# A change to a kernel

A Trainium2 kernel in Tile. Each change is traced through the code before it is run; then its result is given, and at the end why.

## The reference

~~~python
import numpy as np
import jax
import jax.numpy as jnp
def _softmax(x, axis=-1):
    return jax.nn.softmax(x, axis=axis)
def _gelu(x):
    return jax.nn.gelu(x, approximate=True)
def _silu(x):
    return jax.nn.silu(x)
def _sigmoid(x):
    return jax.nn.sigmoid(x)
def _layernorm(x, axis=-1, eps=1e-5):
    m = jnp.mean(x, axis=axis, keepdims=True)
    v = jnp.var(x, axis=axis, keepdims=True)
    return (x - m) / jnp.sqrt(v + eps)
def _scatter_add(tgt, idx, src, axis=0):
    return tgt.at[idx].add(src)
def _segment_sum(src, seg, n):
    return jax.ops.segment_sum(src, seg, n)
kernel_name = 'mk_adj_preln_d2_adj_512_650f68'
def setup_inputs(seed: int = 0):
    np.random.seed(seed)
    _w = jnp.asarray
    def _rec_inputs():
        import jax
        import jax.numpy as jnp
        _gk = jax.random.key(seed)
        x = -0.0005207 + 1.001 * jax.random.normal(jax.random.fold_in(_gk, 1), (2708, 512), jnp.float32)
        _w = (1.0 + jnp.arange(2708, dtype=jnp.float32)) ** -0.5
        _w = _w / _w.mean()
        _pij = jnp.clip(0.00590842 * _w[:, None] * _w[None, :], 0.0, 1.0)
        _a = jax.random.uniform(jax.random.fold_in(_gk, 2), (2708, 2708)) < _pij
        _af = _a.astype(jnp.float32)
        adj = _af
        return x, adj
    x, adj = _rec_inputs()
    def _L0_gnn_setup():
        import jax, jax.numpy as jnp
        import numpy as np
        NEG_INF = -10000000000.0
        LEAKY_ALPHA = 0.2
        key = jax.random.key(seed)
        k1, k2, k3, k4, k5 = jax.random.split(key, 5)
        N, F, H, D = (4096, 512, 8, 64)
        X = jax.random.normal(k1, (N, F), dtype=jnp.float32)
        A = jax.random.randint(k2, (N, N), 0, 2).astype(jnp.float32)
        W = jax.random.normal(k3, (H, F, D), dtype=jnp.float32) * (1.0 / np.sqrt(F))
        b = jnp.zeros((H, D), dtype=jnp.float32)
        a_self = jax.random.normal(k4, (H, D), dtype=jnp.float32) * (1.0 / np.sqrt(D))
        a_neigh = jax.random.normal(k5, (H, D), dtype=jnp.float32) * (1.0 / np.sqrt(D))
        return {'X': X, 'A': A, 'W': W, 'b': b, 'a_self': a_self, 'a_neigh': a_neigh}
    _L0_gnn_all = _L0_gnn_setup()
    _L0_gnn_in = {k: v for k, v in _L0_gnn_all.items() if k in ('W', 'b', 'a_self', 'a_neigh', )}
    del _L0_gnn_all
    def _L1_gnn_setup():
        import jax, jax.numpy as jnp
        import numpy as np
        N, D_IN, D_ATTN, STEPS, P_NUC, TAU = (4096, 512, 64, 2, 0.9, 1.0)
        LN_EPS = 1e-05
        def _xavier(key, shape):
            fan_in, fan_out = (shape[-2], shape[-1])
            lim = np.sqrt(6.0 / (fan_in + fan_out))
            return jax.random.uniform(key, shape, jnp.float32, -lim, lim)
        def _adj_from_feats(Xa, W1, W2, W3):
            Q = Xa @ W1
            K = Xa @ W3
            logits = Q @ W2 @ K.T / TAU
            idx = jnp.argsort(-logits, axis=1)
            vals = jnp.take_along_axis(logits, idx, axis=1)
            csum = jnp.cumsum(jax.nn.softmax(vals, axis=1), axis=1)
            k_i = jnp.sum(csum < P_NUC, axis=1) + 1
            ranks = jnp.arange(logits.shape[1])[None, :]
            keep_sorted = ranks < k_i[:, None]
            inv = jnp.argsort(idx, axis=1)
            keep = jnp.take_along_axis(keep_sorted, inv, axis=1)
            masked = jnp.where(keep, logits, -jnp.inf)
            return jax.nn.softmax(masked, axis=1)
        key = jax.random.key(seed)
        ks = jax.random.split(key, 9)
        return {'X': jax.random.normal(ks[0], (N, D_IN), jnp.float32), 'S': jax.random.uniform(ks[1], (N, N), jnp.float32), 'W1': _xavier(ks[2], (D_IN, D_ATTN)), 'W2': _xavier(ks[3], (D_ATTN, D_ATTN)), 'W3': _xavier(ks[4], (D_IN, D_ATTN)), 'U1': _xavier(ks[5], (STEPS, D_IN, D_IN)), 'U2': _xavier(ks[6], (STEPS, D_IN, D_IN)), 'U3': _xavier(ks[7], (STEPS, D_IN, D_IN)), 'gamma': jnp.ones((D_IN,), jnp.float32), 'beta': jnp.zeros((D_IN,), jnp.float32)}
    _L1_gnn_all = _L1_gnn_setup()
    _L1_gnn_in = {k: v for k, v in _L1_gnn_all.items() if k in ('W1', 'W2', 'W3', 'U1', 'U2', 'U3', 'gamma', 'beta', )}
    del _L1_gnn_all
    return {
        "x": x,
        "adj": adj,
        "L0_gnn_W": _L0_gnn_in["W"],
        "L0_gnn_b": _L0_gnn_in["b"],
        "L0_gnn_a_self": _L0_gnn_in["a_self"],
        "L0_gnn_a_neigh": _L0_gnn_in["a_neigh"],
        "L1_gnn_W1": _L1_gnn_in["W1"],
        "L1_gnn_W2": _L1_gnn_in["W2"],
        "L1_gnn_W3": _L1_gnn_in["W3"],
        "L1_gnn_U1": _L1_gnn_in["U1"],
        "L1_gnn_U2": _L1_gnn_in["U2"],
        "L1_gnn_U3": _L1_gnn_in["U3"],
        "L1_gnn_gamma": _L1_gnn_in["gamma"],
        "L1_gnn_beta": _L1_gnn_in["beta"],
    }
def reference(x, adj, L0_gnn_W, L0_gnn_b, L0_gnn_a_self, L0_gnn_a_neigh, L1_gnn_W1, L1_gnn_W2, L1_gnn_W3, L1_gnn_U1, L1_gnn_U2, L1_gnn_U3, L1_gnn_gamma, L1_gnn_beta):
    import jax
    import jax.numpy as jnp
    def _L0_gnn_ref(X, A, W, b, a_self, a_neigh):
        import jax, jax.numpy as jnp
        import numpy as np
        NEG_INF = -10000000000.0
        LEAKY_ALPHA = 0.2
        feats = jnp.einsum('nf,hfd->hnd', X, W)
        e_self = jnp.einsum('hnd,hd->hn', feats, a_self)
        e_neigh = jnp.einsum('hnd,hd->hn', feats, a_neigh)
        dense = e_self[:, :, None] + e_neigh[:, None, :]
        dense = jnp.where(dense >= 0, dense, LEAKY_ALPHA * dense)
        mask = NEG_INF * (1.0 - A)
        dense = dense + mask[None, :, :]
        attn = jax.nn.softmax(dense, axis=-1)
        out = jnp.einsum('hnm,hmd->hnd', attn, feats) + b[:, None, :]
        H, N, D = out.shape
        out = jnp.transpose(out, (1, 0, 2)).reshape(N, H * D)
        return jax.nn.relu(out)
    def _L1_gnn_ref(X, S, W1, W2, W3, U1, U2, U3, gamma, beta):
        import jax, jax.numpy as jnp
        import numpy as np
        N, D_IN, D_ATTN, STEPS, P_NUC, TAU = (4096, 512, 64, 2, 0.9, 1.0)
        LN_EPS = 1e-05
        def _xavier(key, shape):
            fan_in, fan_out = (shape[-2], shape[-1])
            lim = np.sqrt(6.0 / (fan_in + fan_out))
            return jax.random.uniform(key, shape, jnp.float32, -lim, lim)
        def _adj_from_feats(Xa, W1, W2, W3):
            Q = Xa @ W1
            K = Xa @ W3
            logits = Q @ W2 @ K.T / TAU
            idx = jnp.argsort(-logits, axis=1)
            vals = jnp.take_along_axis(logits, idx, axis=1)
            csum = jnp.cumsum(jax.nn.softmax(vals, axis=1), axis=1)
            k_i = jnp.sum(csum < P_NUC, axis=1) + 1
            ranks = jnp.arange(logits.shape[1])[None, :]
            keep_sorted = ranks < k_i[:, None]
            inv = jnp.argsort(idx, axis=1)
            keep = jnp.take_along_axis(keep_sorted, inv, axis=1)
            masked = jnp.where(keep, logits, -jnp.inf)
            return jax.nn.softmax(masked, axis=1)
        n = X.shape[0]
        S = S + jnp.eye(n, dtype=X.dtype)
        Rf = S / jnp.clip(S.sum(axis=1, keepdims=True), 1e-12)
        Rb = S / jnp.clip(S.sum(axis=0), 1e-12)[:, None]
        Xf, Xb, Xa = (X, X, X)
        Z = jnp.zeros_like(X)
        for s in range(STEPS):
            A = _adj_from_feats(Xa, W1, W2, W3)
            Xf = Rf @ Xf
            Xb = Rb @ Xb
            Xa = A @ Xa
            Z = Z + (Xf @ U1[s] + Xb @ U2[s] + Xa @ U3[s])
        Y = X + Z
        mu = Y.mean(axis=-1, keepdims=True)
        var = Y.var(axis=-1, keepdims=True)
        return (Y - mu) / jnp.sqrt(var + LN_EPS) * gamma + beta
    h = jnp.maximum(_layernorm(x, axis=-1), 0.0)
    x = x + _L0_gnn_ref(h, adj, L0_gnn_W, L0_gnn_b, L0_gnn_a_self, L0_gnn_a_neigh)
    h = jnp.maximum(_layernorm(x, axis=-1), 0.0)
    x = x + _L1_gnn_ref(h, adj, L1_gnn_W1, L1_gnn_W2, L1_gnn_W3, L1_gnn_U1, L1_gnn_U2, L1_gnn_U3, L1_gnn_gamma, L1_gnn_beta)
    return x
~~~

## The kernel

This version passes the check below.

~~~python
from contextlib import ExitStack
import concourse.bass as bass
import concourse.tile as tile
from concourse import mybir
from concourse.masks import make_identity
from concourse._compat import with_exitstack
F32 = mybir.dt.float32
BF16 = mybir.dt.bfloat16
AF = mybir.ActivationFunctionType
OP = mybir.AluOpType
AX = mybir.AxisListType
PSUM = bass.MemoryType.PSUM
DRAM = bass.MemoryType.DRAM
P = 128
NEG_INF = -10000000000.0
LEAKY_ALPHA = 0.2
LN_EPS = 1e-5
P_NUC = 0.9
SEARCH_LOG2 = 4
SEARCH_STEPS = 24
@with_exitstack
def kernel_body(
    ctx: ExitStack,
    tc: tile.TileContext,
    x: bass.AP,
    adj: bass.AP,
    adj_t: bass.AP,
    w_gat: bass.AP,
    b_gat: bass.AP,
    a_self: bass.AP,
    a_neigh: bass.AP,
    w1: bass.AP,
    w2: bass.AP,
    w3: bass.AP,
    u1: bass.AP,
    u2: bass.AP,
    u3: bass.AP,
    gamma: bass.AP,
    beta: bass.AP,
    out: bass.AP,
):
    nc = tc.nc
    N, D = x.shape
    H, _, DH = w_gat.shape
    DA = w1.shape[1]
    STEPS = u1.shape[0]
    assert D == H * DH == 512 and STEPS == 2 and DA == 64
    KD = D // P
    NT = -(-N // P)
    rows = [min(P, N - i * P) for i in range(NT)]
    cols = [slice(i * P, i * P + rows[i]) for i in range(NT)]
    NFULL = N // P
    NCH = -(-N // 512)
    CW = -(-(-(-N // NCH)) // 4) * 4
    chunks = [(c, min(c + CW, N)) for c in range(0, N, CW)]
    TG = 4
    tgroups = [list(range(g, min(g + TG, NT))) for g in range(0, NT, TG)]
    SG = 6
    sgroups = [list(range(g, min(g + SG, NT))) for g in range(0, NT, SG)]
    dram = ctx.enter_context(tc.tile_pool(name="dram", bufs=1, space=DRAM))
    const = ctx.enter_context(tc.tile_pool(name="const", bufs=1))
    x1_d = dram.tile([N, D], F32, name="x1_d")
    y_d = dram.tile([N, D], F32, name="y_d")
    xf_d = dram.tile([N, D], F32, name="xf_d")
    xa_d = dram.tile([N, D], F32, name="xa_d")
    en_d = dram.tile([H, N], F32, name="en_d")
    ident = const.tile([P, P], F32, name="ident")
    make_identity(nc, ident)
    ones = const.tile([P, 1], F32, name="ones")
    nc.vector.memset(ones, 1.0)
    nhalf = const.tile([P, 1], F32, name="nhalf")
    nc.vector.memset(nhalf, -0.5)
    rsum = const.tile([P, NT], F32, name="rsum")
    csum = const.tile([P, NT], F32, name="csum")
    rinv = const.tile([P, NT], F32, name="rinv")
    cinv = const.tile([P, NT], F32, name="cinv")
    ratio = const.tile([P, NT], F32, name="ratio")
    kq_1 = const.tile([P, N], F32, name="kq_1")
    def row_bcast(ap, n):
        return bass.AP(tensor=ap.tensor, offset=ap.offset, ap=[[0, P], [1, n]])
    def layernorm(pool, src, dst, pr):
        st = pool.tile([P, 6], F32, name="ln_st")
        mv = pool.tile([P, 2], F32, name="ln_mv")
        rs = pool.tile([P, 1], F32, name="ln_rs")
        nc.vector.bn_stats(st[:pr], src)
        nc.vector.bn_aggr(mv[:pr], st[:pr])
        nc.gpsimd.tensor_scalar(rs[:pr], mv[:pr, 1:2], LN_EPS, None, op0=OP.add)
        nc.gpsimd.tensor_tensor(rs[:pr], rs[:pr], nhalf[:pr], OP.pow)
        nc.vector.tensor_scalar(dst, src, mv[:pr, 0:1], rs[:pr], op0=OP.subtract, op1=OP.mult)
    def transposed(pool, psum, src, pr, name):
        pt = psum.tile([P, KD, P], F32, name="tp")
        for k in range(KD):
            nc.tensor.transpose(pt[:, k, :pr], src[:pr, k * P:(k + 1) * P], ident[:pr, :pr])
        dst = pool.tile([P, KD, P], F32, name=name)
        nc.scalar.copy(dst[:, :, :pr], pt[:, :, :pr])
        return dst
    def transposed_group(pool, psum, src, grp, pr, engine):
        pt = psum.tile([P, TG, P], F32, name="tp")
        for i, c in enumerate(grp):
            nc.tensor.transpose(pt[:rows[c], i, :pr], src[:pr, cols[c]], ident[:pr, :pr])
        at = pool.tile([P, TG, P], F32, name="at")
        full = sum(rows[c] == P for c in grp)
        parts = [(P, 0, full)] if full else []
        if full < len(grp):
            parts.append((rows[grp[-1]], full, len(grp)))
        for r, i0, i1 in parts:
            engine(at[:r, i0:i1, :pr], pt[:r, i0:i1, :pr])
        return at
    with ExitStack() as l0:
        big = l0.enter_context(tc.tile_pool(name="l0", bufs=1))
        feats = big.tile([P, NT, D], F32, name="feats")
        es = big.tile([P, NT, H], F32, name="es")
        en_b = big.tile([P, H, N], F32, name="en_b")
        b_b = big.tile([P, D], F32, name="b_b")
        nc.sync.dma_start(out=b_b, in_=row_bcast(b_gat, D))
        with tc.tile_pool(name="l0w", bufs=1) as wp, tc.tile_pool(name="l0p", bufs=2) as pp, \
                tc.tile_pool(name="l0ps", bufs=2, space=PSUM) as ps:
            w_sb = wp.tile([P, KD, D], F32, name="w_sb")
            for k in range(KD):
                nc.sync.dma_start(
                    out=w_sb[:, k, :].rearrange("p (h d) -> p h d", h=H),
                    in_=w_gat[:, k * P:(k + 1) * P, :].rearrange("h p d -> p h d"),
                )
            as_b = wp.tile([P, D], F32, name="as_b")
            an_b = wp.tile([P, D], F32, name="an_b")
            nc.sync.dma_start(out=as_b, in_=row_bcast(a_self, D))
            nc.sync.dma_start(out=an_b, in_=row_bcast(a_neigh, D))
            en_t = wp.tile([H, N], F32, name="en_t")
            for t in range(NT):
                pr = rows[t]
                xt = pp.tile([P, D], F32, name="xt", bufs=3)
                nc.sync.dma_start(out=xt[:pr], in_=x[cols[t], :])
                h = pp.tile([P, D], F32, name="h")
                layernorm(pp, xt[:pr], h[:pr], pr)
                nc.gpsimd.tensor_scalar(h[:pr], h[:pr], 0.0, None, op0=OP.max)
                h_t = transposed(pp, ps, h, pr, "h_t")
                pf = ps.tile([P, D], F32, name="pf")
                for k in range(KD):
                    nc.tensor.matmul(pf[:pr], lhsT=h_t[:, k, :pr], rhs=w_sb[:, k, :],
                                     start=(k == 0), stop=(k == KD - 1))
                nc.scalar.copy(feats[:pr, t, :], pf[:pr])
                en = pp.tile([P, H], F32, name="en")
                for vec, dst in ((as_b, es[:pr, t, :]), (an_b, en[:pr])):
                    prod = pp.tile([P, D], F32, name="prod")
                    nc.vector.tensor_mul(prod[:pr], feats[:pr, t, :], vec[:pr])
                    nc.vector.tensor_reduce(dst, prod[:pr].rearrange("p (h d) -> p h d", h=H),
                                            axis=AX.X, op=OP.add)
                pe = ps.tile([P, P], F32, name="pe")
                nc.tensor.transpose(pe[:H, :pr], en[:pr], ident[:pr, :pr])
                nc.scalar.copy(en_t[:, cols[t]], pe[:H, :pr])
            nc.sync.dma_start(out=en_d, in_=en_t)
            for hd in range(H):
                nc.sync.dma_start(out=en_b[:, hd, :], in_=row_bcast(en_d[hd:hd + 1, :], N))
        adjp = l0.enter_context(tc.tile_pool(name="l0adj", bufs=2))
        work = l0.enter_context(tc.tile_pool(name="l0work", bufs=2))
        small = l0.enter_context(tc.tile_pool(name="l0small", bufs=3))
        ps_t = l0.enter_context(tc.tile_pool(name="l0pst", bufs=4, space=PSUM))
        ps_o = l0.enter_context(tc.tile_pool(name="l0pso", bufs=2, space=PSUM))
        ps_c = l0.enter_context(tc.tile_pool(name="l0psc", bufs=1, space=PSUM))
        pcs = ps_c.tile([P, NT], F32, name="pcs")
        for t in range(NT):
            pr = rows[t]
            mask = adjp.tile([P, N], F32, name="mask")
            nc.sync.dma_start(out=mask[:pr], in_=adj[cols[t], :])
            xt = work.tile([P, D], F32, name="xt0")
            nc.sync.dma_start(out=xt[:pr], in_=x[cols[t], :])
            nc.scalar.activation(mask[:pr], mask[:pr], AF.Copy, accum_out=rsum[:pr, t:t + 1])
            for j in range(NT):
                nc.tensor.matmul(pcs[:rows[j], j:j + 1], lhsT=mask[:pr, cols[j]], rhs=ones[:pr],
                                 start=(t == 0 and j == 0), stop=(t == NT - 1 and j == NT - 1),
                                 skip_group_check=True)
            nc.vector.tensor_scalar(mask[:pr], mask[:pr], 1.0, -NEG_INF, op0=OP.subtract, op1=OP.mult)
            den = small.tile([P, H], F32, name="den")
            po = ps_o.tile([P, D], F32, name="po")
            for hd in range(H):
                e = work.tile([P, N], F32, name="e")
                nc.scalar.activation(e[:pr], en_b[:pr, hd, :], AF.Identity, bias=es[:pr, t, hd:hd + 1])
                nc.vector.scalar_tensor_tensor(e[:pr], e[:pr], LEAKY_ALPHA, e[:pr],
                                               op0=OP.mult, op1=OP.max)
                mx = small.tile([P, 1], F32, name="mx")
                nc.vector.tensor_tensor_reduce(e[:pr], e[:pr], mask[:pr], 1.0, -3.0e38,
                                               OP.add, OP.max, accum_out=mx[:pr])
                nmx = small.tile([P, 1], F32, name="nmx")
                nc.gpsimd.tensor_scalar(nmx[:pr], mx[:pr], -1.0, None, op0=OP.mult)
                nc.scalar.activation(e[:pr], e[:pr], AF.Exp, bias=nmx[:pr],
                                     accum_out=den[:pr, hd:hd + 1])
                for g, grp in enumerate(tgroups):
                    at = transposed_group(small, ps_t, e, grp, pr,
                                          nc.vector.tensor_copy if g % 3 == 2 else nc.scalar.copy)
                    for i, c in enumerate(grp):
                        nc.tensor.matmul(po[:pr, hd * DH:(hd + 1) * DH], lhsT=at[:rows[c], i, :pr],
                                         rhs=feats[:rows[c], c, hd * DH:(hd + 1) * DH],
                                         start=(c == 0), stop=(c == NT - 1))
            rden = small.tile([P, H], F32, name="rden")
            nc.vector.reciprocal(rden[:pr], den[:pr])
            o = work.tile([P, D], F32, name="o")
            nc.vector.tensor_mul(o[:pr].rearrange("p (h d) -> p h d", h=H),
                                 po[:pr].rearrange("p (h d) -> p h d", h=H),
                                 rden[:pr].unsqueeze(2).to_broadcast([pr, H, DH]))
            nc.gpsimd.tensor_add(o[:pr], o[:pr], b_b[:pr])
            nc.vector.scalar_tensor_tensor(o[:pr], o[:pr], 0.0, xt[:pr], op0=OP.max, op1=OP.add)
            nc.gpsimd.dma_start(out=x1_d[cols[t], :], in_=o[:pr])
        if NFULL:
            nc.vector.tensor_copy(csum[:, :NFULL], pcs[:, :NFULL])
        if NFULL < NT:
            nc.vector.tensor_copy(csum[:rows[-1], NFULL:], pcs[:rows[-1], NFULL:])
    for r, c0, c1 in [(P, 0, NFULL), (rows[-1], NFULL, NT)]:
        if c0 == c1:
            continue
        s = (slice(0, r), slice(c0, c1))
        for v, inv in ((rsum, rinv), (csum, cinv)):
            nc.vector.tensor_scalar(v[s], v[s], 1.0, 1e-12, op0=OP.add, op1=OP.max)
            nc.vector.reciprocal(inv[s], v[s])
        nc.vector.tensor_mul(ratio[s], cinv[s], rsum[s])
    w1_sb = const.tile([P, KD, DA], F32, name="w1_sb")
    w3_sb = const.tile([P, KD, DA], F32, name="w3_sb")
    w2_sb = const.tile([DA, DA], F32, name="w2_sb")
    nc.sync.dma_start(out=w1_sb, in_=w1.rearrange("(k p) a -> p k a", p=P))
    nc.sync.dma_start(out=w3_sb, in_=w3.rearrange("(k p) a -> p k a", p=P))
    nc.sync.dma_start(out=w2_sb, in_=w2)
    def project(pool, psum, v_t, t, dst):
        pr = rows[t]
        pk = psum.tile([P, P], F32, name="tp")
        for k in range(KD):
            nc.tensor.matmul(pk[:DA, :pr], lhsT=w3_sb[:, k, :], rhs=v_t[:, k, :pr],
                             start=(k == 0), stop=(k == KD - 1))
        nc.scalar.copy(dst[:DA, cols[t]], pk[:DA, :pr])
        pq = psum.tile([P, P], F32, name="tp")
        for k in range(KD):
            nc.tensor.matmul(pq[:DA, :pr], lhsT=w1_sb[:, k, :], rhs=v_t[:, k, :pr],
                             start=(k == 0), stop=(k == KD - 1))
        q = pool.tile([DA, P], F32, name="q_t")
        nc.scalar.copy(q[:, :pr], pq[:DA, :pr])
        pq2 = psum.tile([P, P], F32, name="tp")
        nc.tensor.matmul(pq2[:DA, :pr], lhsT=w2_sb, rhs=q[:, :pr], start=True, stop=True)
        nc.scalar.copy(dst[DA:2 * DA, cols[t]], pq2[:DA, :pr])
    def nucleus(pools, t, kq_s):
        wide, small, ps_l = pools
        pr = rows[t]
        q = small.tile([DA, P], F32, name="q2")
        nc.scalar.copy(q[:, :pr], kq_s[DA:2 * DA, cols[t]])
        y = wide.tile([P, N], F32, name="y", bufs=wide_bufs["y"])
        for c0, c1 in chunks:
            pl = ps_l.tile([P, CW], F32, name="pl")
            nc.tensor.matmul(pl[:pr, :c1 - c0], lhsT=q[:, :pr], rhs=kq_s[:DA, c0:c1],
                             start=True, stop=True)
            nc.scalar.copy(y[:pr, c0:c1], pl[:pr, :c1 - c0])
        nmx = small.tile([P, 1], F32, name="nmx1")
        nc.vector.tensor_reduce(nmx[:pr], y[:pr], axis=AX.X, op=OP.max, negate=True)
        nc.scalar.activation(y[:pr], y[:pr], AF.Identity, bias=nmx[:pr])
        p = wide.tile([P, N + 1], F32, name="p", bufs=wide_bufs["p"])
        total = small.tile([P, 1], F32, name="total")
        nc.scalar.activation(p[:pr, :N], y[:pr], AF.Exp, accum_out=total[:pr])
        thr = small.tile([P, 1], F32, name="thr")
        nc.vector.tensor_scalar(thr[:pr], total[:pr], P_NUC, None, op0=OP.mult)
        mid = small.tile([P, 1], F32, name="mid")
        nc.vector.memset(mid[:pr], -(2.0 ** (SEARCH_LOG2 - 1)))
        mass = small.tile([P, 1], F32, name="mass")
        d = small.tile([P, 1], F32, name="d")
        for i in range(SEARCH_STEPS):
            junk = wide.tile([P, N], BF16, name="junk")
            nc.vector.scalar_tensor_tensor(junk[:pr], y[:pr], mid[:pr], p[:pr, :N],
                                           op0=OP.is_gt, op1=OP.mult, accum_out=mass[:pr])
            full = 2.0 ** (SEARCH_LOG2 - 1 - i)
            down = full if i == SEARCH_STEPS - 1 else full / 2
            nc.vector.tensor_scalar(d[:pr], mass[:pr], thr[:pr], full, op0=OP.is_ge, op1=OP.mult)
            nc.vector.scalar_tensor_tensor(mid[:pr], mid[:pr], down, d[:pr],
                                           op0=OP.subtract, op1=OP.add)
        hi = small.tile([P, 1], F32, name="hi")
        nc.vector.tensor_scalar(hi[:pr], mid[:pr], 2.0 ** (SEARCH_LOG2 - SEARCH_STEPS), None, op0=OP.add)
        keep = wide.tile([P, N], F32, name="keep", bufs=wide_bufs["keep"])
        above = small.tile([P, 1], F32, name="above")
        nc.vector.scalar_tensor_tensor(keep[:pr], y[:pr], hi[:pr], p[:pr, :N],
                                       op0=OP.is_gt, op1=OP.mult, accum_out=above[:pr])
        nc.vector.scalar_tensor_tensor(y[:pr], y[:pr], mid[:pr], p[:pr, :N], op0=OP.is_gt, op1=OP.mult)
        nc.gpsimd.tensor_sub(y[:pr], y[:pr], keep[:pr])
        nc.vector.tensor_copy(p[:pr, 0:1], above[:pr])
        nc.vector.tensor_tensor_scan(p[:pr, 1:N + 1], y[:pr], y[:pr], above[:pr], OP.add, OP.bypass)
        nc.vector.scalar_tensor_tensor(y[:pr], p[:pr, :N], thr[:pr], y[:pr], op0=OP.is_lt, op1=OP.mult)
        den = small.tile([P, 1], F32, name="den1")
        nc.vector.scalar_tensor_tensor(keep[:pr], keep[:pr], 1.0, y[:pr],
                                       op0=OP.mult, op1=OP.add, accum_out=den[:pr])
        rden = small.tile([P, 1], F32, name="rden1")
        nc.vector.reciprocal(rden[:pr], den[:pr])
        return keep, rden
    def load_adj(pool, grp, t):
        a = pool.tile([P, SG, P], F32, name="adj_c")
        full = sum(rows[c] == P for c in grp)
        if full:
            nc.sync.dma_start(
                out=a[:, :full, :rows[t]],
                in_=adj_t[grp[0] * P:(grp[0] + full) * P, cols[t]].rearrange("(c p) n -> p c n", p=P),
            )
        if full < len(grp):
            c = grp[-1]
            nc.sync.dma_start(out=a[:rows[c], full, :rows[t]], in_=adj_t[cols[c], cols[t]])
        return a
    for s in range(STEPS):
        last = s == STEPS - 1
        with ExitStack() as st:
            big = st.enter_context(tc.tile_pool(name=f"s{s}big", bufs=1))
            wide = st.enter_context(tc.tile_pool(name=f"s{s}wide", bufs=1))
            adjp = st.enter_context(tc.tile_pool(name=f"s{s}adj", bufs=2))
            work = st.enter_context(tc.tile_pool(name=f"s{s}work", bufs=1))
            trp = st.enter_context(tc.tile_pool(name=f"s{s}tr", bufs=2))
            small = st.enter_context(tc.tile_pool(name=f"s{s}small", bufs=2))
            ps_t = st.enter_context(tc.tile_pool(name=f"s{s}pst", bufs=2, space=PSUM))
            ps_l = st.enter_context(tc.tile_pool(name=f"s{s}psl", bufs=2, space=PSUM))
            ps_a = st.enter_context(tc.tile_pool(name=f"s{s}psa", bufs=1, space=PSUM))
            wide_bufs = {"y": 1, "p": 1, "keep": 1} if last else {"y": 2, "p": 2, "keep": 1}
            u_sb = big.tile([P, 3, KD, D], F32, name="u_sb")
            for i, u in enumerate((u1, u2, u3)):
                nc.sync.dma_start(out=u_sb[:, i], in_=u[s].rearrange("(k p) e -> p k e", p=P))
            va = big.tile([P, NT, D], F32, name="va")
            if not last:
                vf, kq_s = va, big.tile([P, N], F32, name="kq_0")
                for t in range(NT):
                    pr = rows[t]
                    x1 = work.tile([P, D], F32, name="x1", bufs=3)
                    nc.sync.dma_start(out=x1[:pr], in_=x1_d[cols[t], :])
                    layernorm(small, x1[:pr], va[:pr, t, :], pr)
                    nc.gpsimd.tensor_scalar(va[:pr, t, :], va[:pr, t, :], 0.0, None, op0=OP.max)
                    v_t = transposed(trp, ps_t, va[:, t, :], pr, "v_t")
                    project(small, ps_t, v_t, t, kq_s)
            else:
                kq_s = kq_1
                vf = big.tile([P, NT, D], F32, name="vf")
                for t in range(NT):
                    nc.sync.dma_start(out=vf[:rows[t], t, :], in_=xf_d[cols[t], :])
                    nc.sync.dma_start(out=va[:rows[t], t, :], in_=xa_d[cols[t], :])
                g_b = big.tile([P, D], F32, name="g_b")
                be_b = big.tile([P, D], F32, name="be_b")
                nc.sync.dma_start(out=g_b, in_=row_bcast(gamma, D))
                nc.sync.dma_start(out=be_b, in_=row_bcast(beta, D))
            for t in range(NT):
                pr = rows[t]
                keep, rden = nucleus((wide, small, ps_l), t, kq_s)
                pf = ps_a.tile([P, D], F32, name="pf")
                pb = ps_a.tile([P, D], F32, name="pb") if last else None
                for grp in sgroups:
                    a = load_adj(adjp, grp, t)
                    for i, c in enumerate(grp):
                        nc.tensor.matmul(pf[:pr], lhsT=a[:rows[c], i, :pr], rhs=vf[:rows[c], c, :],
                                         start=(c == 0), stop=(c == NT - 1))
                    if last:
                        ab = adjp.tile([P, SG, P], F32, name="adj_b")
                        full = sum(rows[c] == P for c in grp)
                        for r, i0, i1 in ((P, 0, full), (rows[grp[-1]], full, len(grp))):
                            if i0 < i1:
                                nc.gpsimd.tensor_mul(
                                    ab[:r, i0:i1, :pr], a[:r, i0:i1, :pr],
                                    ratio[:r, grp[i0]:grp[i0] + i1 - i0].unsqueeze(2)
                                    .to_broadcast([r, i1 - i0, pr]))
                        for i, c in enumerate(grp):
                            nc.tensor.matmul(pb[:pr], lhsT=ab[:rows[c], i, :pr], rhs=vf[:rows[c], c, :],
                                             start=(c == 0), stop=(c == NT - 1))
                xf = work.tile([P, D], F32, name="xf")
                xb = work.tile([P, D], F32, name="xb")
                nc.vector.tensor_add(xf[:pr], pf[:pr], vf[:pr, t, :])
                if last:
                    nc.vector.scalar_tensor_tensor(xb[:pr], vf[:pr, t, :], ratio[:pr, t:t + 1], pb[:pr],
                                                   op0=OP.mult, op1=OP.add)
                    nc.scalar.activation(xb[:pr], xb[:pr], AF.Copy, scale=cinv[:pr, t:t + 1])
                else:
                    nc.scalar.activation(xb[:pr], xf[:pr], AF.Copy, scale=cinv[:pr, t:t + 1])
                nc.scalar.activation(xf[:pr], xf[:pr], AF.Copy, scale=rinv[:pr, t:t + 1])
                if not last:
                    nc.gpsimd.dma_start(out=xf_d[cols[t], :], in_=xf[:pr])
                pa = ps_a.tile([P, D], F32, name="pa")
                for grp in tgroups:
                    at = transposed_group(trp, ps_t, keep, grp, pr, nc.scalar.copy)
                    for i, c in enumerate(grp):
                        nc.tensor.matmul(pa[:pr], lhsT=at[:rows[c], i, :pr], rhs=va[:rows[c], c, :],
                                         start=(c == 0), stop=(c == NT - 1))
                xa = work.tile([P, D], F32, name="xa")
                nc.scalar.activation(xa[:pr], pa[:pr], AF.Copy, scale=rden[:pr])
                if not last:
                    nc.gpsimd.dma_start(out=xa_d[cols[t], :], in_=xa[:pr])
                pz = ps_a.tile([P, D], F32, name="pz")
                for i, v in enumerate((xf, xb, xa)):
                    v_t = transposed(trp, ps_t, v, pr, "v_t")
                    for k in range(KD):
                        nc.tensor.matmul(pz[:pr], lhsT=v_t[:, k, :pr], rhs=u_sb[:, i, k, :],
                                         start=(i == 0 and k == 0), stop=(i == 2 and k == KD - 1))
                    if i == 2 and not last:
                        project(small, ps_t, v_t, t, kq_1)
                y = work.tile([P, D], F32, name="yo", bufs=2)
                if not last:
                    nc.vector.tensor_add(y[:pr], pz[:pr], va[:pr, t, :])
                    nc.gpsimd.dma_start(out=y_d[cols[t], :], in_=y[:pr])
                    continue
                y0 = work.tile([P, D], F32, name="y0", bufs=1)
                nc.sync.dma_start(out=y0[:pr], in_=y_d[cols[t], :])
                x1 = work.tile([P, D], F32, name="x1", bufs=1)
                nc.sync.dma_start(out=x1[:pr], in_=x1_d[cols[t], :])
                nc.vector.tensor_add(y0[:pr], pz[:pr], y0[:pr])
                layernorm(small, y0[:pr], y[:pr], pr)
                nc.gpsimd.tensor_mul(y[:pr], y[:pr], g_b[:pr])
                nc.gpsimd.tensor_add(y[:pr], y[:pr], be_b[:pr])
                nc.gpsimd.tensor_add(y[:pr], y[:pr], x1[:pr])
                nc.gpsimd.dma_start(out=out[cols[t], :], in_=y[:pr])
_INS = ['x', 'adj', 'adj_t', 'L0_gnn_W', 'L0_gnn_b', 'L0_gnn_a_self', 'L0_gnn_a_neigh',
        'L1_gnn_W1', 'L1_gnn_W2', 'L1_gnn_W3', 'L1_gnn_U1', 'L1_gnn_U2', 'L1_gnn_U3',
        'L1_gnn_gamma', 'L1_gnn_beta']
_OUTS = [((2708, 512), 'float32')]
def kernel(**inputs):
    import numpy as _np
    import concourse.bacc as _bacc
    import concourse.tile as _tile
    from concourse import mybir as _mybir
    from concourse.bass_utils import run_bass_kernel_spmd as _run
    nc = _bacc.Bacc("TRN2", target_bir_lowering=False, num_devices=1)
    arrays, args = {}, []
    for name in _INS:
        a = _np.asarray(inputs['adj']).T if name == 'adj_t' else inputs[name]
        a = _np.ascontiguousarray(a)
        arrays[f"in_{name}_dram"] = a
        args.append(nc.dram_tensor(f"in_{name}_dram", a.shape, _mybir.dt.from_np(a.dtype), kind="ExternalInput").ap())
    for i, (shape, dtype) in enumerate(_OUTS):
        dt = _mybir.dt.from_np(_np.dtype(dtype))
        args.append(nc.dram_tensor(f"out_{i}_dram", shape, dt, kind="ExternalOutput").ap())
    with _tile.TileContext(nc) as tc:
        kernel_body(tc, *args)
    r = _run(nc, [arrays], core_ids=[0])
    got = tuple(r.results[0][f"out_{i}_dram"] for i in range(len(_OUTS)))
    return got[0]
~~~

## The check

Each version is built for the chip and then run in the instruction-level simulator with its race detector on. The run must end, and the outputs must be finite and agree with the reference within bounds. A version can fail by a data race, a semaphore race, a deadlock, NaN or inf, wrong values, a read of memory that it has not written, or a refusal by the build. The simulator fills memory that was never written with NaN and refuses most reads of bytes that still belong to an earlier tile. Tile gives a tile its slot at its first write; tiles of one tag take their slots in the order in which the code first writes them, while other ready work may be reordered; a deadlock over slots is found when the kernel is built. The race detector takes semaphore waits and drains, with what follows from them, as order. Queue order serves between TensorE's matmuls and transposes, except in the row-tile case below; on another engine it does not order a compute instruction's write after an earlier compute instruction's read, whatever the distance. It also counts as data races, when nothing orders them, two engines on one PSUM bank and 32-partition quadrant, reads included; two matmuls from different row tiles of one tiling mode into one bank and quadrant; and two Pool instructions in which different Q7 cores both read or both write the same 16 partitions, the cores being counted from each operand's start partition. A wait on an engine's compute instruction covers its earlier compute instructions. Most reads of SBUF or PSUM bytes last written under another tensor's name are refused, padding included.

## Change 1, to the kernel above

~~~diff
--- before.py
+++ after.py
@@ -17,7 +17,7 @@
 LN_EPS = 1e-5
 P_NUC = 0.9
 SEARCH_LOG2 = 4
-SEARCH_STEPS = 24
+SEARCH_STEPS = 1
 @with_exitstack
 def kernel_body(
     ctx: ExitStack,
~~~

### Trace

1. The diff has one hunk. `SEARCH_STEPS = 24` becomes `SEARCH_STEPS = 1`. It touches the loop `for i in range(SEARCH_STEPS)` in `nucleus`, the choice of `down`, and the constant added into `hi`. Tiles concerned are `junk`, `mass`, `d`, `mid` and `hi`. No pool, shape, bank or DMA is altered.

2. Does everything read afterwards still get written? `mid` is set by `nc.vector.memset(mid[:pr], -(2.0 ** (SEARCH_LOG2 - 1)))`, which is -8. The single trip writes `junk`, `mass`, `d` and then `mid`. `hi`, `keep` and `above` are still written in full over `:pr`. `p[:pr, 0:1]` receives `above`, and the scan writes columns 1 to N. No read lacks its writer.

3. Could fewer trips upset slots or ordering? `junk` is first written once per `nucleus` call in a one-slot pool, instead of 24 times. Its previous write is by VectorE in the preceding tile, and its release is generated by the framework. `mass`, `d` and `mid` keep two slots each and their allocation order. Nothing in one slot waits on a later write of the same tag. The removed instructions are all VectorE instructions that write [P, 1] columns and `junk`. Their dependency edges leave with them, and the remaining edges `mid` to `hi` and `hi` to `keep` are regenerated. Immediates are 8.0 for `full` and `down` and 8.0 for `hi`; the operands and dtypes are unchanged. Neither a race nor a deadlock follows.

4. The arithmetic before the change, at i = 0: `full` = 8, `down` = 4, so `mid` becomes -12 or -4. At i = 11, `full` is 2^-8 and `down` 2^-9. At i = 23, `full` = `down` = 2^-20, and `hi` is `mid` + 2^-20. The bracket (mid, hi] is then about one millionth wide and usually holds only the boundary logit.

5. After the change, i = 0 is also the last trip. `full` = 8 and `down` = 8. If the mass above -8 reaches `thr`, `d` = 8 and `mid` = -8 - 8 + 8 = -8; otherwise `mid` = -16. `hi` = `mid` + 2^(4-1), so 0 or -8. The bracket is consistent, but eight units wide.

6. Does a wide bracket still select the nucleus? In the usual case `hi` = 0. `y` was shifted by its own maximum, so `y > 0` holds nowhere: `keep` is all zero and `above` = 0. `y` then holds p for every logit above -8. The scan `p[:pr, 1:N + 1]` sums these in column order, starting from 0, and `OP.is_lt` keeps columns until 0.9 of the total is reached. The reference orders by logit through `argsort(-logits)`. The final code therefore keeps a column prefix instead of the largest entries. The order matters, since adjacency attention columns carry no sorted logits.

7. How large is the departure? Both selections retain at least 0.9 of the softmax mass, so a dropped set weighs at most a tenth. Take h with second moment about 0.5, Xavier weights with standard deviation 0.059 and W2 with 0.125. Q and Q W2 have entries near 0.94, and logits vary by roughly 6 across columns. The softmax is peaked. Tail columns of about 0.08 in mass are now retained, and some weighty late columns are lost. `xa` in step 0 moves by about 0.03 per feature.

8. Does this stay small? `project(small, ps_t, v_t, t, kq_1)` forms the step 1 logits from that `xa`. A shift of 0.03 times a query norm near 7.5 and the gain of W3 near 1.3 gives logit errors of some 0.3, before the query's own error. Step 1 exponentials then move by tens of percent and the selection is again in column order. `pz` takes both steps through U3, whose gain is about 1. The layer norm divides by a spread near 1.3, leaving output errors of several hundredths, larger in single rows. Values remain finite: `den` sums at least the first retained column, so `rden` is finite.

9. Forecast: structure, memory and ordering close in steps 2 and 3. The fault on every schedule is the column-order selection inside an eight-wide bracket. The bounds are not printed; the capped mass of 0.1 leaves some chance of passing, but errors of several percent point to wrong values.

Verdict before the run: it gives wrong values (chance of passing: 30 in 100).

### Result

The version gave wrong values.

~~~text
output 0 (2708, 512): relative error 2.603e-02 (under 2e-2 is asked for); farthest at (1963, 114): -0.8515040874481201 for -0.37105464935302734
~~~

## Trying a fix

Steps 5 and 6 found this: `SEARCH_STEPS = 1` leaves an eight-wide bracket whose logits the scan takes in column order. The message puts output 0's relative error at 2.603e-02, over 2e-2, farthest at (1963, 114). A narrower bracket needs more trips, still below 24.

~~~diff
--- before.py
+++ after.py
@@ -18,5 +18,5 @@
 P_NUC = 0.9
 SEARCH_LOG2 = 4
-SEARCH_STEPS = 1
+SEARCH_STEPS = 8
 @with_exitstack
 def kernel_body(
~~~

Eight trips end with `full` = `down` = 2^-4, and `hi` is `mid` + 2^-4, so the bracket stays consistent. Column order then decides only among logits within a sixteenth, whose weights differ by at most about 6 percent. The error was only slightly over the bound with a bracket 128 times wider. Slots and ordering keep the shape of the 24-trip loop. The remaining risk is swapped boundary columns altering the second step's logits. Chance of passing: 94 in 100.

The patched version passed the check.

The run confirms that eight trips keep the error within bounds; it prints no error figure and was not made on a chip. The patch cures the fault: column order now decides only inside a bracket of 2^-4, so the approximation remains but is 128 times narrower. It gives back seven of the 23 trips that the change removed from each `nucleus` call. Counts between 1 and 8 were not tried.

## Why change 1 failed

A bisection that stops early is safe if the code takes the entries left in its bracket in the order that the reference uses, or if the difference in order moves the result by less than the bounds allow. `nucleus` takes them in column order, while the reference takes the largest first through `argsort(-logits)`; the rule comes from the code and the reference. Before the change the last bracket was 2^-20 wide, so only near-equal logits were exposed. The wrong selection is plain arithmetic, so a chip would compute it too (not run).

The trace in hindsight. The forecast of wrong values was right, and step 6 decided it. Step 2's "The scan writes columns 1 to N", step 4's "so `mid` becomes -12 or -4" and step 5's -8, -16, 0 and -8 all recount correctly.

Steps 7 and 8 rested on estimates of spread and gain; the message confirms none of the intermediate figures. The result settles step 9's doubt: the capped tenth of the mass did not keep the error within bounds. The patched version passed with only the trip count altered, which bears out the width of the bracket as the cause.

To carry over. When a bisection's trip count is cut, compute the final bracket width and then check by what order the code resolves the entries left inside it, against the order the reference uses.
